# A change to a kernel

A Trainium2 kernel in raw Bass. Each change is traced through the code before it is run; then its result is given, and at the end why.

## The inputs

From the reference program:

~~~python
kernel_name = 'mk_hybrid_d1_jaxref_r8_65fd55'
~~~

The reference program's inputs, by name, type and shape:

~~~text
L0_attn_a_x: float32 [4, 1024, 128]
L0_attn_a_conv_w: float32 [128, 1, 4]
L0_attn_a_conv_b: float32 [128]
L0_attn_a_qk_w: float32 [256, 128]
L0_attn_a_v_w: float32 [256, 128]
L0_attn_a_g_w: float32 [256, 128]
L0_attn_a_g_b: float32 [256]
L0_attn_a_o_w: float32 [128, 256]
L0_attn_a_ln_g: float32 [128]
L0_attn_a_ln_b: float32 [128]
L0_attn_a_freqs: float32 [16, 16]
L0_attn_a_gamma: float32 [16, 1, 1]
L0_attn_b_Wq: float32 [128, 128]
L0_attn_b_Wk: float32 [128, 128]
L0_attn_b_Wv: float32 [128, 128]
L0_attn_b_Wo: float32 [128, 128]
L0_ffn_wqkv: float32 [2, 128, 1536]
L0_ffn_q_scale: float32 [2, 64]
L0_ffn_k_scale: float32 [2, 64]
L0_ffn_wo: float32 [2, 512, 128]
L0_ffn_ln_g: float32 [2, 128]
L0_ffn_ln_b: float32 [2, 128]
L0_ffn_w1: float32 [2, 128, 682]
L0_ffn_b1: float32 [2, 682]
L0_ffn_w2: float32 [2, 341, 128]
L0_ffn_b2: float32 [2, 128]
~~~

## The kernel

This version passes the check below. Parts that the changes do not touch are left out, as marked.

~~~python
import math
from contextlib import ExitStack
import concourse.bass as bass
from concourse import mybir
P = 128
NB, T = 4, 1024
NT = T // P
PAD = 4
EPS = 1e-5
F32 = mybir.dt.float32
BF16 = mybir.dt.bfloat16
ALU = mybir.AluOpType
ACT = mybir.ActivationFunctionType
AX_X = mybir.AxisListType.X
DEPTH = 2
NH, DH = 8, 64
INNER = NH * DH
NPAIR = NH // 2
WIN = 64
WK = P + WIN
HID_DIM = P * 4 * 2 // 3
NHC = 3
HC = -(-HID_DIM // NHC)
QUAD = 4
NQ = NH // QUAD
NSTEP = NB * NQ
LAG = 3
PR = 4
CT = 2
TABLES = CT + 1 + 10 * CT + 2
BH, BD = 16, 8
BG = 4
NG = NB * BH // BG
PARTS = 3
KS9 = PARTS * PARTS * BD
def hidden(j):
    return min(HC, HID_DIM - j * HC)
class Count:
    def __init__(self, sem, per, credit=0):
        self.sem, self.per, self.credit = sem, per, credit
    def at(self, g, k):
        return g * self.per + (self.credit + k)
def allocators(nc, ctx, prefix):
    def sb(name, shape, dt=F32):
        return ctx.enter_context(nc.sbuf_tensor(prefix + name, shape, dt))
    def ps(name, shape, dt=F32):
        return ctx.enter_context(nc.psum_tensor(prefix + name, shape, dt))
    def sem(name):
        return nc.alloc_semaphore(prefix + name)
    return sb, ps, sem
class Norm:
    N = 512
    def __init__(self, sb, sem, keep, chunks, banks, sq=None):
        self.keep, self.chunks, self.banks = keep, chunks, banks
        self.sq = sb("n_sq", [P, 2, self.N]) if sq is None else sq
        self.hc = sb("n_hc", [P, 2, self.N])
        self.rs = sb("n_rs", [P, 2, self.N])
        self.s_centred = sem("n_centred")
        self.s_squared = sem("n_squared")
        self.s_copied = sem("n_copied")
        self.s_var = sem("n_var")
        self.s_ln = sem("n_ln")
        self.s_rstd = sem("n_rstd")
        self.s_out = sem("n_out")
# ... lines 65 to 111 left out
def ffn_stage(nc, d, keep, stage):
    X, ident = keep["X"], keep["ident"]
    with nc.cleanup_on_exit(), ExitStack() as ctx:
        sb, ps, sem = allocators(nc, ctx, f"ffn{stage}_")
        Y = sb("Y", [P, 2, NB, PAD + T])
        U = sb("U", [P, NB, PAD + T])
        Wqkv = sb("Wqkv", [P, 3, INNER])
        Wo = sb("Wo", [P, NPAIR, P])
        W1 = sb("W1", [P, 2, NHC, HC])
        W2 = sb("W2", [HC, NHC, P])
        B1 = sb("B1", [HC, 2, NHC])
        B2 = sb("B2", [P, 1])
        LG = sb("LG", [P, 1])
        LB = sb("LB", [P, 1])
        QS = sb("QS", [P, 2, DH])
        rope = sb("rope", [P, 2, NT, 2, DH])
        rope0 = sb("rope0", [P, NT, 2, DH])
        masks = sb("masks", [P, NT, P], BF16)
        H1 = sb("H1", [P, NB, P])
        RAW = sb("RAW", [P, 2, 2, NH, DH])
        SQ = sb("SQ", [P, 2, NH, DH])
        SS = sb("SS", [P, 2 * NH])
        SC = sb("SC", [P, 2, 2 * NH])
        RN = sb("RN", [P, 2, 2 * NH])
        mhalf = sb("mhalf", [P, 2 * NH])
        T1 = sb("T1", [P, 2, 2, NH, DH])
        T2 = sb("T2", [P, 2, 2, NH, DH])
        QK = sb("QK", [P, 2, NPAIR, P])
        QT = sb("QT", [P, 2, NPAIR, 2, P])
        KT = sb("KT", [P, NB, NPAIR, WK])
        Vcur = sb("Vcur", [P, NB, INNER])
        Voff = sb("Voff", [P, NB, INNER])
        NM = sb("NM", [P, PR, QUAD])
        DEN = sb("DEN", [P, PR, QUAD])
        RDEN = sb("RDEN", [P, PR, QUAD])
        PB = sb("PB", [P, PR, QUAD, P])
        PT = sb("PT", [P, 2, QUAD, P])
        OT = sb("OT", [P, NPAIR, NB, P])
        H2 = sb("H2", [P, NB, P])
        HN = sb("HN", [P, NB * P])
        AG = sb("AG", [HC, 2, NHC, NB * P])
        proj_ps = [ps(f"proj{i}", [P, 512]) for i in range(2)]
        score_ps = [ps(f"score{i}", [P, 512]) for i in range(2)]
        turn_ps = [ps(f"turn{i}", [P, 512]) for i in range(2)]
        mlp_ps = [ps(f"mlp{i}", [P, 512]) for i in range(2)]
        norm = Norm(sb, sem, keep, NB * T // Norm.N, [proj_ps[0], proj_ps[1], score_ps[0], score_ps[1]],
                    sq=T1[:, 0, :, :, :].rearrange("p c h k -> p c (h k)"))
        SQ2, HC2, RS = norm.rs[:, 1, :], norm.hc[:, 0, :], norm.rs[:, 0, :]
        s_const, s_w, s_zero, s_scaled, s_added = (sem(n) for n in ("const", "w", "zero", "scaled", "added"))
        s_half = sem("half")
        count = lambda name, per, credit=0: Count(sem(name), per, credit)
        h1_low, h1_high = count("h1_low", 1), count("h1_high", 1)
        qk_proj, v_proj = count("qk_proj", 2 * NB), count("v_proj", NB, 1)
        raw = count("raw", 2 * NB)
        sumsq, clamped, rnorm = count("sumsq", NB, 1), count("clamped", NB, 1), count("rnorm", NB, 2)
        roped, rope_sum, qk = count("roped", NB, 2), count("rope_sum", NB), count("qk", NB, 2)
        qk_turned = count("qk_turned", 2 * NB, 1)
        qt, kshift, kt = count("qt", NB, 1), count("kshift", NB), count("kt", NB, NB)
        vshift, v_ready = count("vshift", NB), count("v_ready", NB, NB)
        scores, negmax, probs = count("scores", NSTEP, NSTEP), count("negmax", NSTEP), count("probs", NSTEP, 2)
        rden, normed = count("rden", NSTEP), count("normed", NSTEP)
        p_turned, pt = count("p_turned", NSTEP, PR), count("pt", NSTEP)
        o, ot = count("o", NSTEP, NSTEP), count("ot", NSTEP, 2)
        MLP_MM = 3 + 2 * NHC + 1
        mlp_mm = count("mlp_mm", MLP_MM, MLP_MM)
        u, h2 = count("u", 1), count("h2", 1)
        centred, squared = count("centred", 1), count("squared", 1)
        lnvar, rstd, hn = count("lnvar", 1), count("rstd", 1), count("hn", 2)
        gate, value = count("gate", NHC, 1), count("value", NHC)
        gelu, hid, ynext = count("gelu", 1), count("hid", 1), count("ynext", 1, NT)
        PROJ_USE = [("qt", 1), ("kt", 1), ("q", 2), ("k", 2), ("v", 2)]
        def proj_use(kind, b):
            place = next(i for i, use in enumerate(PROJ_USE) if use[0] == kind)
            return len(PROJ_USE) * (b - PROJ_USE[place][1]) + place
        def proj_bank(kind, b):
            return proj_ps[proj_use(kind, b) % 2]
        def wait_proj_bank(pe, kind, b, g):
            step, place = divmod(proj_use(kind, b) - 2, len(PROJ_USE))
            was, ahead = PROJ_USE[place]
            c = step + ahead
            if was in "qk":
                pe.wait_ge(raw.sem, raw.at(g, 2 * c + 1 + "qk".index(was)))
            elif was == "v":
                pe.wait_ge(v_ready.sem, v_ready.at(g, c + 1))
            elif was == "qt":
                pe.wait_ge(qt.sem, qt.at(g, c + 1))
            else:
                pe.wait_ge(kt.sem, kt.at(g, c + 1))
        MLP_AT = {(1, 0): 0, (1, 1): 1, (2, 0): 2, (2, 1): 3, (3, 0): 4, (3, 1): 5}
        def groups(eng, enter, attention, quad, mlp):
            def run(g, t, l, now, before, ahead):
                for b in range(NB):
                    if b == 2 and ahead:
                        attention("h1", 0, g + 1, t + 1, l)
                    for r in range(NQ):
                        if now or NQ * b + r < LAG:
                            quad(NQ * b + r, g, t, now, before)
                        name, to = (("turn", b + 1), ("proj", b + 2))[r]
                        if to < NB and now:
                            attention(name, to, g, t, l)
                        if to >= NB and ahead:
                            attention(name, to - NB, g + 1, t + 1, l)
                        if before and (b, r) in MLP_AT:
                            mlp(MLP_AT[b, r], g - 1, t - 1, l)
            with eng.Fori(0, DEPTH) as l:
                enter(l)
                g = l * NT
                attention("h1", 0, g, 0, l)
                attention("proj", 0, g, 0, l)
                attention("turn", 0, g, 0, l)
                attention("proj", 1, g, 0, l)
                run(g, 0, l, True, False, True)
                with eng.Fori(1, NT - 1) as t:
                    run(l * NT + t, t, l, True, True, True)
                run(l * NT + NT - 1, NT - 1, l, True, True, False)
                run(l * NT + NT, NT, l, False, True, False)
        def cols(t, late=0):
            return bass.ds(t * P + (PAD - late), P)
        NLOAD = 2 + 5 * NHC + 5 + 2
        block = ctx.enter_context(nc.Block())
        @block.sync
        def _(sp):
            sp.dma_start(masks[:, :, :], d["band"]).then_inc(s_const, 16)
            sp.wait_ge(s_zero, 2)
            with sp.Fori(0, DEPTH) as l:
                sp.wait_ge(ynext.sem, l * NT + NT)
                def load(dst, src):
                    sp.dma_start(dst, src).then_inc(s_w, 16)
                load(Wqkv[:, :, :], d["wqkv"][bass.ds(l, 1), :, :].rearrange("a k (c n) -> k (a c) n", c=3))
                load(Wo[:, :, :], d["wo"][bass.ds(l, 1), :, :].rearrange("a (q k) n -> k (a q) n", k=P))
                for j in range(NHC):
                    n = hidden(j)
                    for h in range(2):
                        at = h * HID_DIM + j * HC
                        load(W1[:, h, j, 0:n], d["w1"][bass.ds(l, 1), :, at:at + n].rearrange("a k n -> k (a n)"))
                        load(B1[0:n, h, j:j + 1], d["b1"][bass.ds(l, 1), at:at + n].rearrange("a n -> n a"))
                    load(W2[0:n, j, :], d["w2"][bass.ds(l, 1), j * HC:j * HC + n, :].rearrange("a k n -> k (a n)"))
                load(B2[:, :], d["b2"][bass.ds(l, 1), :].rearrange("a n -> n a"))
                load(LG[:, :], d["ln_g"][bass.ds(l, 1), :].rearrange("a n -> n a"))
                load(LB[:, :], d["ln_b"][bass.ds(l, 1), :].rearrange("a n -> n a"))
                load(QS[:, 0, :], d["q_scale"][bass.ds(l, 1), :].broadcast_to([P, DH]))
                load(QS[:, 1, :], d["k_scale"][bass.ds(l, 1), :].broadcast_to([P, DH]))
                load(rope0[:, :, :, :], d["rope"][0])
                sp.wait_ge(s_scaled, 3 * l + 1)
                load(rope0[:, :, :, :], d["rope"][1])
        @block.tensor
        def _(pe):
            norm.tensor(pe, lambda c: X[:, c * 512:(c + 1) * 512])
            pe.wait_ge(s_const, 16)
            pe.sem_inc(scores.sem, scores.credit)
            pe.sem_inc(v_proj.sem, v_proj.credit)
            pe.sem_inc(qk_turned.sem, qk_turned.credit)
            pe.sem_inc(p_turned.sem, p_turned.credit)
            pe.sem_inc(o.sem, o.credit)
            pe.sem_inc(mlp_mm.sem, mlp_mm.credit)
            def enter(l):
                pe.wait_ge(s_w, l * (16 * NLOAD) + 16 * NLOAD)
            def attention(name, n, g, t, l):
                if name == "proj":
                    b = n
                    if b == 0:
                        pe.wait_ge(h1_low.sem, h1_low.at(g, 1))
                        pe.wait_ge(h1_high.sem, h1_high.at(g, 1))
                    for c, kind in enumerate("qkv"):
                        wait_proj_bank(pe, kind, b, g)
                        done = v_proj if kind == "v" else qk_proj
                        pe.matmul(proj_bank(kind, b)[:, :], H1[:, b, :], Wqkv[:, c, :], start=True, stop=True)\
                          .then_inc(done.sem, 1)
                if name == "turn":
                    b = n
                    pe.wait_ge(qk.sem, qk.at(g, b + 1))
                    for c, kind in enumerate(("qt", "kt")):
                        wait_proj_bank(pe, kind, b, g)
                        bank = proj_bank(kind, b)
                        for p in range(NPAIR):
                            last = pe.transpose(bank[:, p * P:(p + 1) * P], QK[:, c, p, :], ident[:, :])
                        last.then_inc(qk_turned.sem, 1)
            def quad(n, g, t, now, before):
                if now:
                    s, b, r = n, n // NQ, n % NQ
                    if r == 0:
                        pe.wait_ge(qt.sem, qt.at(g, b + 1))
                        pe.wait_ge(kt.sem, kt.at(g, b + 1))
                    pe.wait_ge(probs.sem, probs.at(g, s - 1))
                    bank = score_ps[s % 2]
                    mask = masks[:, bass.ds(t, 1), :].broadcast_to([P, QUAD, P])
                    pe.matmul(bank[:, :], keep["identb"][:, :], mask, start=True, stop=True)
                    for i in range(QUAD):
                        p, e = (r * QUAD + i) // 2, i % 2
                        for w in range(2):
                            rows = slice(w * WIN, (w + 1) * WIN)
                            last = pe.matmul(bank[rows, i * P:(i + 1) * P], QT[:, b % 2, p, e, rows],
                                             KT[:, b, p, w * WIN:w * WIN + P], start=False,
                                             stop=True, skip_group_check=True)
                    last.then_inc(scores.sem, 1)
                s = n - (LAG - 1)
                if now if s >= 0 else before:
                    pe.wait_ge(normed.sem, normed.at(g, s + 1))
                    pe.wait_ge(ot.sem, ot.at(g, s - 1))
                    for i in range(QUAD):
                        last = pe.transpose(turn_ps[s % 2][:, i * P:(i + 1) * P], PB[:, s % PR, i, :], ident[:, :])
                    last.then_inc(p_turned.sem, 1)
                s = n - LAG
                if now if s >= 0 else before:
                    b, r = s % NSTEP // NQ, s % NQ
                    pe.wait_ge(pt.sem, pt.at(g, s + 1))
                    if r == 0:
                        pe.wait_ge(v_ready.sem, v_ready.at(g, s // NQ + 1))
                    for i in range(QUAD):
                        head, e = r * QUAD + i, i % 2
                        for w, V in enumerate((Voff, Vcur)):
                            at = (i // 2) * P + w * WIN
                            last = pe.matmul(turn_ps[s % 2][e * DH:(e + 1) * DH, at:at + WIN],
                                             V[:, b, head * DH:(head + 1) * DH],
                                             PT[:, s % 2, i, w * WIN:(w + 1) * WIN], start=True, stop=True)
                    last.then_inc(o.sem, 1)
            def mlp(n, g, t, l):
                bank = mlp_ps
                if n == 0:
                    pe.wait_ge(ot.sem, ot.at(g, NSTEP))
                    pe.wait_ge(gate.sem, gate.at(g - 1, NHC))
                    for p in range(NPAIR):
                        last = pe.matmul(bank[0][:, :], Wo[:, p, :], OT[:, p, :, :], start=(p == 0),
                                         stop=(p == NPAIR - 1))
                    last.then_inc(mlp_mm.sem, 1)
                if n == 1:
                    pe.wait_ge(h2.sem, h2.at(g, 1))
                    pe.wait_ge(ynext.sem, ynext.at(g - 1, 1))
                    pe.matmul(bank[1][:, :], keep["centre"][:, :], H2[:, :, :], start=True, stop=True)\
                      .then_inc(mlp_mm.sem, 1)
                if n == 2:
                    pe.wait_ge(squared.sem, squared.at(g, 1))
                    pe.wait_ge(u.sem, u.at(g, 1))
                    pe.matmul(bank[0][:, :], keep["mean"][:, :], SQ2, start=True, stop=True)\
                      .then_inc(mlp_mm.sem, 1)
                if n in (3, 4):
                    for j in ((0,) if n == 3 else range(1, NHC)):
                        if j == 0:
                            pe.wait_ge(hn.sem, hn.at(g, 2))
                            pe.wait_ge(centred.sem, centred.at(g, 1))
                            pe.wait_ge(lnvar.sem, lnvar.at(g, 1))
                        else:
                            pe.wait_ge(value.sem, value.at(g, j))
                        pe.matmul(bank[1][0:HC, :], W1[:, 0, j, :], HN[:, :], start=True, stop=True)\
                          .then_inc(mlp_mm.sem, 1)
                        if j:
                            pe.wait_ge(gate.sem, gate.at(g, j))
                        pe.matmul(bank[0][0:HC, :], W1[:, 1, j, :], HN[:, :], start=True, stop=True)\
                          .then_inc(mlp_mm.sem, 1)
                if n == 5:
                    pe.wait_ge(hid.sem, hid.at(g, 1))
                    pe.wait_ge(value.sem, value.at(g, NHC))
                    for j in range(NHC):
                        last = pe.matmul(bank[1][:, :], W2[:, j, :], AG[:, 0, j, :], start=(j == 0),
                                         stop=(j == NHC - 1))
                    last.then_inc(mlp_mm.sem, 1)
            groups(pe, enter, attention, quad, mlp)
        @block.scalar
        def _(act):
            norm.scalar(act)
            act.sem_inc(qt.sem, qt.credit)
            act.sem_inc(v_ready.sem, v_ready.credit)
            act.sem_inc(probs.sem, probs.credit)
            act.sem_inc(ot.sem, ot.credit)
            act.wait_ge(norm.s_out, norm.chunks)
            act.wait_ge(s_zero, 5)
            def enter(l):
                act.wait_ge(s_w, l * (16 * NLOAD) + 16 * NLOAD)
            def attention(name, n, g, t, l):
                if name == "h1":
                    act.wait_ge(ynext.sem, ynext.at(g - NT, 1))
                    act.wait_ge(v_proj.sem, v_proj.at(g, 0))
                    act.activation(H1[64:P, :, :], Y[64:P, bass.ds(l, 1), :, cols(t, 1)]
                                   .rearrange("p a b c -> p (a b) c"), ACT.Copy).then_inc(h1_high.sem, 1)
                if name == "proj":
                    b = n
                    act.wait_ge(sumsq.sem, sumsq.at(g, b))
                    act.wait_ge(roped.sem, roped.at(g, b - 1))
                    for c in range(2):
                        act.wait_ge(qk_proj.sem, qk_proj.at(g, 2 * b + c + 1))
                        bank = proj_bank("qk"[c], b)[:, :].rearrange("p (h e) -> p h e", e=DH)
                        act.activation(SQ[:, c, :, :], bank, ACT.Square)
                        act.activation(RAW[:, b % 2, c, :, :], bank, ACT.Copy).then_inc(raw.sem, 1)
                    act.wait_ge(v_proj.sem, v_proj.at(g, b + 1))
                    act.wait_ge(vshift.sem, vshift.at(g, b + 1))
                    bank = proj_bank("v", b)
                    act.activation(Vcur[:, b, :], bank[:, :], ACT.Copy)
                    act.activation(Voff[WIN:P, b, :], bank[0:WIN, :], ACT.Copy).then_inc(v_ready.sem, 1)
                if name == "turn":
                    b = n
                    act.wait_ge(qk_turned.sem, qk_turned.at(g, 2 * b + 1))
                    act.wait_ge(scores.sem, scores.at(g, NQ * (b - 1)))
                    bank = proj_bank("qt", b)[:, :].rearrange("p (q c) -> p q c", q=NPAIR)
                    act.activation(QT[0:DH, b % 2, :, 0, :], bank[0:DH], ACT.Copy)
                    act.activation(QT[DH:P, b % 2, :, 1, :], bank[DH:P], ACT.Copy).then_inc(qt.sem, 1)
            def quad(n, g, t, now, before):
                if now:
                    s = n
                    act.wait_ge(negmax.sem, negmax.at(g, s + 1))
                    act.wait_ge(p_turned.sem, p_turned.at(g, s - PR + 1))
                    for i in range(QUAD):
                        last = act.activation(PB[:, s % PR, i, :], score_ps[s % 2][:, i * P:(i + 1) * P],
                                              ACT.Exp, bias=NM[:, s % PR, i:i + 1],
                                              accum_out=DEN[:, s % PR, i:i + 1])
                    last.then_inc(probs.sem, 1)
                s = n - LAG
                if now if s >= 0 else before:
                    act.wait_ge(o.sem, o.at(g, s + 1))
                    if s == 0:
                        act.wait_ge(mlp_mm.sem, mlp_mm.at(g - 1, 1))
                    b, p = s % NSTEP // NQ, (s % NQ) * QUAD // 2
                    act.activation(OT[:, p:p + QUAD // 2, b, :],
                                   turn_ps[s % 2][:, 0:QUAD // 2 * P].rearrange("p (q c) -> p q c", c=P),
                                   ACT.Copy).then_inc(ot.sem, 1)
            def mlp(n, g, t, l):
                if n == 0:
                    act.wait_ge(u.sem, u.at(g, 1))
                    act.activation(H2[0:64, :, :], U[0:64, :, cols(t)], ACT.Copy)
                    act.activation(H2[64:P, :, :], U[64:P, :, cols(t, 1)], ACT.Copy).then_inc(h2.sem, 1)
                if n == 1:
                    act.wait_ge(centred.sem, centred.at(g, 1))
                    act.activation(SQ2, HC2, ACT.Square).then_inc(squared.sem, 1)
                if n == 2:
                    act.wait_ge(mlp_mm.sem, mlp_mm.at(g, 3))
                    act.activation(RS, mlp_ps[0][:, :], ACT.Ln, bias=keep["eps"][:, :]).then_inc(lnvar.sem, 1)
                    act.wait_ge(lnvar.sem, lnvar.at(g, 1))
                    act.activation(RS, RS, ACT.Exp, scale=-0.5).then_inc(rstd.sem, 1)
                if n in (3, 4):
                    for j in ((0,) if n == 3 else range(1, NHC)):
                        act.wait_ge(mlp_mm.sem, mlp_mm.at(g, 4 + 2 * j))
                        act.activation(AG[:, 0, j, :], mlp_ps[1][0:HC, :], ACT.Identity,
                                       bias=B1[:, 0, j:j + 1]).then_inc(value.sem, 1)
                if n == 4:
                    act.wait_ge(gate.sem, gate.at(g, NHC))
                    act.activation(AG[:, 1, :, :], AG[:, 1, :, :], ACT.Gelu).then_inc(gelu.sem, 1)
            groups(act, enter, attention, quad, mlp)
        @block.vector
        def _(dve):
            dve.memset(W1[:, :, :, :], 0.0).then_inc(s_zero, 1)
            dve.memset(W2[:, :, :], 0.0).then_inc(s_zero, 1)
            dve.memset(Y[:, :, :, 0:PAD], 0.0)
            dve.memset(U[:, :, 0:PAD], 0.0).then_inc(s_zero, 1)
            dve.memset(QT[:, :, :, :, :], 0.0)
            dve.memset(KT[:, :, :, :], 0.0).then_inc(s_zero, 1)
            dve.memset(B1[:, :, :], 0.0).then_inc(s_zero, 1)
            dve.memset(Vcur[:, :, :], 0.0)
            dve.memset(Voff[:, :, :], 0.0).then_inc(s_zero, 1)
            def fill(c, hc, rs):
                b, half = c // 2, c % 2
                return dve.tensor_tensor(Y[:, 0, b, PAD + half * 512:PAD + (half + 1) * 512], hc, rs, ALU.mult)
            norm.vector(dve, fill)
            dve.wait_ge(s_zero, 6)
            dve.wait_ge(norm.s_out, norm.chunks)
            for c in (sumsq, clamped, roped, qk, kt, gate, ynext):
                dve.sem_inc(c.sem, c.credit)
            def enter(l):
                dve.wait_ge(s_w, l * (16 * NLOAD) + 16 * (NLOAD - 1))
                spread = lambda a: a.unsqueeze(1).broadcast_to([P, NT] + list(a.shape[1:]))
                dve.tensor_tensor(rope[:, 0, :, :, :], rope0[:, :, :, :], spread(QS[:, :, :]), ALU.mult)\
                   .then_inc(s_scaled, 1)
                dve.wait_ge(s_w, l * (16 * NLOAD) + 16 * NLOAD)
                for h in range(2):
                    a, b = slice(32 * h, 32 * h + 32), slice(32 - 32 * h, 64 - 32 * h)
                    dve.tensor_tensor(rope[:, 1, :, :, a], rope0[:, :, :, a], spread(QS[:, :, b]), ALU.mult)\
                       .then_inc(s_scaled, 1)
                dve.wait_ge(s_scaled, 3 * l + 3)
            def attention(name, n, g, t, l):
                if name == "h1":
                    dve.wait_ge(ynext.sem, ynext.at(g - NT, 1))
                    dve.wait_ge(v_proj.sem, v_proj.at(g, 0))
                    dve.tensor_copy(H1[0:64, :, :], Y[0:64, bass.ds(l, 1), :, cols(t)]
                                    .rearrange("p a b c -> p (a b) c")).then_inc(h1_low.sem, 1)
                if name == "proj":
                    b = n
                    dve.wait_ge(v_ready.sem, v_ready.at(g - 1, b + 1))
                    dve.wait_ge(o.sem, o.at(g - 1, NQ * (b + 1)))
                    dve.tensor_copy(Voff[0:WIN, b, :], Vcur[WIN:P, b, :]).then_inc(vshift.sem, 1)
                    dve.wait_ge(kt.sem, kt.at(g - 1, b + 1))
                    dve.wait_ge(scores.sem, scores.at(g - 1, NQ * (b + 1)))
                    dve.tensor_copy(KT[:, b, :, 0:WIN], KT[:, b, :, P:WK]).then_inc(kshift.sem, 1)
                    dve.wait_ge(raw.sem, raw.at(g, 2 * b + 2))
                    dve.wait_ge(clamped.sem, clamped.at(g, b))
                    dve.reduce_sum(SS[:, :], SQ[:, :, :, :].rearrange("p c h e -> p (c h) e"), AX_X)\
                       .then_inc(sumsq.sem, 1)
                    tab = lambda k: rope[:, k, bass.ds(t, 1), :, :].rearrange("p a c e -> p (a c) e")
                    spread = lambda a: a.unsqueeze(2).broadcast_to([P, 2, NH, a.shape[-1]])
                    dve.wait_ge(qk.sem, qk.at(g, b - 1))
                    dve.tensor_tensor(T1[:, b % 2, :, :, :], RAW[:, b % 2, :, :, :], spread(tab(0)), ALU.mult)
                    dve.wait_ge(sumsq.sem, sumsq.at(g, b + 1))
                    dve.wait_ge(rnorm.sem, rnorm.at(g, b - 1))
                    dve.tensor_scalar(SC[:, b % 2, :], SS[:, :], 1e-24, None, ALU.max).then_inc(clamped.sem, 1)
                    for h in range(2):
                        a, c = slice(32 * h, 32 * h + 32), slice(32 - 32 * h, 64 - 32 * h)
                        last = dve.tensor_tensor(T2[:, b % 2, :, :, a], RAW[:, b % 2, :, :, c],
                                                 spread(tab(1)[:, :, a]), ALU.mult)
                    last.then_inc(roped.sem, 1)
                if name == "turn":
                    b = n
                    dve.wait_ge(rope_sum.sem, rope_sum.at(g, b + 1))
                    dve.wait_ge(rnorm.sem, rnorm.at(g, b + 1))
                    dve.wait_ge(qk_turned.sem, qk_turned.at(g, 2 * b))
                    dve.tensor_tensor(QK[:, :, :, :].rearrange("p c q (e k) -> p (c q e) k", k=DH),
                                      T1[:, b % 2, :, :, :].rearrange("p c h k -> p (c h) k"),
                                      RN[:, b % 2, :].unsqueeze(2).broadcast_to([P, 2 * NH, DH]), ALU.mult)\
                       .then_inc(qk.sem, 1)
                    dve.wait_ge(qk_turned.sem, qk_turned.at(g, 2 * b + 2))
                    dve.wait_ge(kshift.sem, kshift.at(g, b + 1))
                    dve.tensor_copy(KT[:, b, :, WIN:WK], proj_bank("kt", b)[:, :].rearrange("p (q c) -> p q c", q=NPAIR))\
                       .then_inc(kt.sem, 1)
            def quad(n, g, t, now, before):
                if now:
                    s = n
                    dve.wait_ge(scores.sem, scores.at(g, s + 1))
                    dve.tensor_reduce(NM[:, s % PR, :], score_ps[s % 2][:, :].rearrange("p (i k) -> p i k", i=QUAD),
                                      AX_X, ALU.max, negate=True).then_inc(negmax.sem, 1)
                s = n - 1
                if now if s >= 0 else before:
                    dve.wait_ge(probs.sem, probs.at(g, s + 1))
                    dve.reciprocal(RDEN[:, s % PR, :], DEN[:, s % PR, :]).then_inc(rden.sem, 1)
                s = n - (LAG - 1)
                if now if s >= 0 else before:
                    dve.wait_ge(p_turned.sem, p_turned.at(g, s + 1))
                    dve.tensor_copy(PT[:, s % 2, :, :].rearrange("p i k -> p (i k)"), turn_ps[s % 2][:, :])\
                       .then_inc(pt.sem, 1)
            def mlp(n, g, t, l):
                if n == 0:
                    dve.wait_ge(mlp_mm.sem, mlp_mm.at(g, 1))
                    dve.tensor_tensor(U[:, :, cols(t)], mlp_ps[0][:, :].rearrange("p (b c) -> p b c", b=NB),
                                      Y[:, bass.ds(l, 1), :, cols(t)].rearrange("p a b c -> p (a b) c"), ALU.add)\
                       .then_inc(u.sem, 1)
                if n == 1:
                    dve.wait_ge(mlp_mm.sem, mlp_mm.at(g, 2))
                    dve.tensor_copy(HC2, mlp_ps[1][:, :]).then_inc(centred.sem, 1)
                if n == 2:
                    dve.wait_ge(centred.sem, centred.at(g, 1))
                    dve.wait_ge(rstd.sem, rstd.at(g, 1))
                    dve.tensor_tensor(HN[:, :], HC2, RS, ALU.mult).then_inc(hn.sem, 1)
                    dve.wait_ge(hn.sem, hn.at(g, 1))
                    dve.tensor_scalar(HN[:, :], HN[:, :], LG[:, :], LB[:, :], ALU.mult, ALU.add)\
                       .then_inc(hn.sem, 1)
                if n in (3, 4):
                    for j in ((0,) if n == 3 else range(1, NHC)):
                        dve.wait_ge(mlp_mm.sem, mlp_mm.at(g, 5 + 2 * j))
                        dve.tensor_scalar(AG[:, 1, j, :], mlp_ps[0][0:HC, :], B1[:, 1, j:j + 1], None, ALU.add)\
                           .then_inc(gate.sem, 1)
                if n == 4:
                    dve.wait_ge(gelu.sem, gelu.at(g, 1))
                    dve.wait_ge(value.sem, value.at(g, NHC))
                    dve.tensor_tensor(AG[:, 0, :, :], AG[:, 0, :, :], AG[:, 1, :, :], ALU.mult).then_inc(hid.sem, 1)
                if n == 5:
                    other = l * -1 + 1
                    dve.wait_ge(mlp_mm.sem, mlp_mm.at(g, MLP_MM))
                    dve.scalar_tensor_tensor(
                        out=Y[:, bass.ds(other, 1), :, cols(t)].rearrange("p a b c -> p (a b) c"),
                        in0=mlp_ps[1][:, :].rearrange("p (b c) -> p b c", b=NB), scalar=B2[:, 0:1],
                        in1=U[:, :, cols(t)], op0=ALU.add, op1=ALU.add).then_inc(ynext.sem, 1)
            groups(dve, enter, attention, quad, mlp)
            dve.wait_ge(ynext.sem, ynext.at(DEPTH * NT - 1, 1))
            for b in range(NB):
# ... lines 571 to 574 left out
        def _(pool):
            pool.memset(mhalf[:, :], -0.5).then_inc(s_half, 1)
            pool.wait_ge(s_half, 1)
            pool.sem_inc(rnorm.sem, rnorm.credit)
            def attention(name, n, g, t, l):
                if name == "proj":
                    b = n
                    pool.wait_ge(clamped.sem, clamped.at(g, b + 1))
                    pool.tensor_tensor(RN[:, b % 2, :], SC[:, b % 2, :], mhalf[:, :], ALU.pow).then_inc(rnorm.sem, 1)
                    pool.wait_ge(roped.sem, roped.at(g, b + 1))
                    pool.tensor_tensor(T1[:, b % 2, :, :, :], T1[:, b % 2, :, :, :], T2[:, b % 2, :, :, :], ALU.add)\
                        .then_inc(rope_sum.sem, 1)
            def quad(n, g, t, now, before):
                s = n - 1
                if now if s >= 0 else before:
                    pool.wait_ge(rden.sem, rden.at(g, s + 1))
                    pool.tensor_tensor(PB[:, s % PR, :, :], PB[:, s % PR, :, :],
                                       RDEN[:, s % PR, :].unsqueeze(2).broadcast_to([P, QUAD, P]), ALU.mult)\
                        .then_inc(normed.sem, 1)
            groups(pool, lambda l: None, attention, quad, lambda *a: None)
def attn_a_stage(nc, d, keep):
    X, ident = keep["X"], keep["ident"]
    with nc.cleanup_on_exit(), ExitStack() as ctx:
        sb, ps, sem = allocators(nc, ctx, "attn_a_")
        XIN = sb("XIN", [P, NB * NT, P])
        XN = sb("XN", [P, NB, PAD + T])
# ... lines 601 to 615 left out
        XC = sb("XC", [P, T])
        SQ = sb("SQ", [P, T])
        RAW = sb("RAW", [P, T])
        RN = sb("RN", [P, T])
        Q = sb("Q", [P, PAD + T])
        A = sb("A", [P, T])
        G = sb("G", [P, T])
        M = sb("M", [P, T])
        OUT = sb("OUT", [P, CT, T])
# ... lines 625 to 629 left out
        count = lambda name, per, credit=0: Count(sem(name), per, credit)
# ... lines 631 to 639 left out
        NWA = 14
        block = ctx.enter_context(nc.Block())
        @block.sync
        def _(sp):
            for b in range(NB):
                sp.dma_start(XIN[:, b * NT:(b + 1) * NT, :], d["x"][b].rearrange("(t p) c -> p t c", p=P)).then_inc(s_x, 16)
            for n in ("ident", "centre", "mean", "eps", "identb"):
                sp.dma_start(keep[n][:, :], d[n]).then_inc(s_x, 16)
# ... lines 648 to 687 left out
            def product(banks, weights, source):
                for h in range(2):
                    last = pe.matmul(banks[h][:, :], weights, source[:, h * 512:(h + 1) * 512], start=True, stop=True)
                return last
# ... lines 692 to 719 left out
        def both(banks):
            return banks
# ... lines 722 to 733 left out
            def halves(dst, banks, func, **more):
                for h in range(2):
                    last = act.activation(dst[:, h * 512:(h + 1) * 512], banks[h][:, :], func, **more)
                return last
# ... lines 738 to 767 left out
        def _(dve):
# ... lines 769 to 771 left out
            def fill(c, hc, rs):
                b, half = c // 2, c % 2
                return dve.tensor_tensor(XN[:, b, PAD + half * 512:PAD + (half + 1) * 512], hc, rs, ALU.mult)
# ... lines 775 to 779 left out
            BIG = 1.5 * 2.0 ** 23
# ... lines 781 to 783 left out
                def done(ins):
                    nonlocal k
                    k += 1
                    ins.then_inc(s_trig, 1)
                    dve.wait_ge(s_trig, k)
# ... lines 789 to 880 left out
def wait(eng, sem, value):
    if not isinstance(value, int) or value > 0:
        eng.wait_ge(sem, value)
def attn_b_stage(nc, d, keep):
    X = keep["X"]
    with nc.cleanup_on_exit(), ExitStack() as ctx:
        sb, ps, sem = allocators(nc, ctx, "attn_b_")
        XN = sb("XN", [P, NB, T])
        XB = sb("XB", [P, T])
        W = sb("W", [P, 4, P])
# ... lines 891 to 894 left out
        R = sb("R", [P, T])
        RP = sb("RP", [P, 2, PARTS, T], BF16)
        VB = sb("VB", [P, NG, NT, BG, BD + 1])
        VQ = sb("VQ", [P, BG, NT, BD + 1])
        QS = sb("QS", [KS9 + PARTS, BG, T], BF16)
        KS = sb("KS", [KS9 + PARTS, BG, T], BF16)
        ones = sb("ones", [PARTS, BG, T], BF16)
        NX = sb("NX", [P, 2, 2, NT])
        NM = sb("NM", [P, 2, NT])
        NP = sb("NP", [P, 2, PARTS, NT], BF16)
        NR = sb("NR", [P, 2, NT])
        zeros = sb("zeros", [P, NT])
        MT = sb("MT", [PARTS * NT, 2, P], BF16)
        PT = sb("PT", [P, 4, T])
        OS = sb("OS", [BD + 1, 2, T])
        OA = sb("OA", [P, 2, T])
        DA = sb("DA", [P, 2, T])
# ... lines 912 to 914 left out
        qk_dram = nc.dram_tensor("attn_b_qk_parts", (2, PARTS, NB * P, T), BF16, kind="Internal").ap()
        o_dram = nc.dram_tensor("attn_b_o", (NB * BH, BD + 1, T), F32, kind="Internal").ap()
        norm = Norm(sb, sem, keep, NB * T // 512, [o_ps[0], o_ps[1], s1_ps[0], s1_ps[1]])
        s_w, s_set, s_zeros = sem("w"), sem("set"), sem("zeros")
        count = lambda name, per: Count(sem(name), per)
# ... lines 920 to 924 left out
        UNITS = 13
        TURN = 3
# ... lines 927 to 936 left out
        CHUNKS = [(i, c) for i in reversed(range(NT)) for c in range(i // 4 + 1)]
        SLOTS = [1, 1, 1, 1, 1, 1, 2, 2, 2, 1]
        assert len(CHUNKS) == UNITS - 1 and sum(SLOTS) == UNITS
        def over_groups(eng, step, last=NG):
            for h in range(BG):
                step(0, h, True, h >= 1, h >= 2)
            with eng.Fori(1, last) as n:
                for h in range(BG):
                    step(n, h, True, True, True)
        def over_sequences(eng, work):
            work(0)
            with eng.Fori(1, NB) as b:
                work(b)
        def chunk_keys(i, c):
            return c * 512, min((c + 1) * 512, (i + 1) * P)
        block = ctx.enter_context(nc.Block())
        @block.sync
        def _(sp):
# ... lines 955 to 962 left out
            def store_parts(b):
                for w in range(2):
                    sp.wait_ge(p3.sem, p3.at(b, w + 1))
                    sp.dma_start(qk_dram[w][:, bass.ds(b * P, P), :].rearrange("a c t -> c a t"), RP[:, w, :, :])\
                      .then_inc(s_parts_out[w], 16)
# ... lines 968 to 970 left out
            def load(n, h):
                rows = bass.ds(n * (BG * BD) + h * BD, BD)
                for a in range(PARTS):
                    at = slice(a * PARTS * BD, (a + 1) * PARTS * BD)
                    q = qk_dram[0][a, rows, :].unsqueeze(0).broadcast_to([PARTS, BD, T])
                    k = qk_dram[1][:, rows, :]
                    sp.dma_start(QS[at, h, :], q).then_inc(s_load[h], 16)
                    sp.dma_start(KS[at, h, :], k).then_inc(s_load[h], 16)
            for h in range(BG):
                load(0, h)
            def step(n, h, s1, turn, s2, ahead=True):
                k = (h - 1) % BG
                if turn:
                    sp.wait_ge(s1_read.sem, s1_read.at(n, UNITS * h + TURN + 1))
                    sp.dma_start(QS[KS9:KS9 + PARTS, k, :], MT[:, k % 2, :]).then_inc(s_rows[k], 16)
                if s2:
                    k = (h - 2) % BG
                    if ahead:
                        sp.wait_ge(s2_mm.sem, s2_mm.at(n, NT * (h - 1)))
                        load(n + (h - 2 - k) // BG + 1, k)
# ... lines 991 to 994 left out
            for h in range(BG):
                step(NG - 1, h, True, True, True, ahead=h < 2)
            step(NG, 0, False, True, True, ahead=False)
            step(NG, 1, False, False, True, ahead=False)
            for i in range(2):
                sp.wait_ge(s_stored[i], 16 * NG * BG // 2)
# ... lines 1001 to 1008 left out
        def _(pe):
# ... lines 1010 to 1028 left out
            def max_unit(n, h, u):
                i, c = CHUNKS[u if u < TURN else u - 1]
                lo, hi = chunk_keys(i, c)
                bank = s1_ps[(UNITS * h + u) % 2]
                wait(pe, s1_read.sem, s1_read.at(n, UNITS * h + u - 1))
                diagonal = hi == (i + 1) * P
                if diagonal:
                    pe.matmul(bank[:, hi - lo - P:hi - lo], keep["identb"][:, :], causal[:, 0, :], start=True,
                              stop=True)
                pe.matmul(bank[:, 0:hi - lo], QS[0:KS9, h, i * P:(i + 1) * P], KS[0:KS9, h, lo:hi],
                          start=not diagonal, stop=True, skip_group_check=True).then_inc(s1_mm.sem, 1)
            def turn_unit(n, h):
                bank = s1_ps[(UNITS * h + TURN) % 2]
                k = (h - 1) % BG
                wait(pe, s1_read.sem, s1_read.at(n, UNITS * h + TURN - 1))
                pe.wait_ge(parts.sem, parts.at(n, 4 * h))
                pe.matmul(bank[0:PARTS * NT, 0:P], NP[:, k % 2, :, :].rearrange("p a i -> p (a i)"),
                          keep["identb"][:, :], start=True, stop=True).then_inc(s1_mm.sem, 1)
# ... lines 1047 to 1059 left out
            def value_unit(n, h, j):
                k = (h - 2) % BG
                if j == 0:
                    wait(pe, o_read.sem, o_read.at(n, 2 * (h - 2)))
                    pe.wait_ge(vq.sem, vq.at(n, h - 1))
                pe.wait_ge(probs.sem, probs.at(n, NT * (h - 2) + j + 1))
                for half in range(j // 4, 2):
                    lo, hi = max(j * P, half * 512), (half + 1) * 512
                    last = pe.matmul(o_ps[half][0:BD + 1, lo - half * 512:512], VQ[:, k, j, :],
                                     PT[:, j % 4, lo - j * P:hi - j * P], start=(j == 0), stop=(j % 4 == 3),
                                     skip_group_check=True)
                last.then_inc(pv.sem, 1)
            def step(n, h, s1, turn, s2):
                if s1:
                    pe.wait_ge(s_load[h], 96 * (n + 1))
# ... lines 1075 to 1078 left out
                for slot, units in enumerate(SLOTS):
                    if s2 and slot < NT:
                        exp_unit(n, h, slot)
                    for u in range(u, u + units):
                        if u == TURN:
                            if turn:
                                turn_unit(n, h)
                            elif s1:
# ... lines 1087 to 1090 left out
                    u += 1
                    if s2 and slot >= 2:
                        value_unit(n, h, slot - 2)
            over_groups(pe, step)
# ... lines 1095 to 1105 left out
        def _(act):
            norm.scalar(act)
            def split(b):
                for w in range(2):
                    act.wait_ge(rsum.sem, rsum.at(b, w + 1))
                    wait(act, s_parts_out[w], 16 * b)
                    act.activation(RP[:, w, 0, :], R[:, :], ACT.Copy).then_inc(p1.sem, 1)
                    act.wait_ge(r1.sem, r1.at(b, w + 1))
                    act.activation(RP[:, w, 1, :], R[:, :], ACT.Copy).then_inc(p2.sem, 1)
            over_sequences(act, split)
            def step(n, h, s1, turn, s2):
                if not s2:
                    return
                def copy_out(half):
                    act.wait_ge(pv.sem, pv.at(n, NT * (h - 2) + 4 * half + 4))
                    if half == 0:
                        wait(act, s_stored[h % 2], 32 * n + 16 * (h // 2 - 1))
                    act.activation(OS[:, h % 2, half * 512:(half + 1) * 512], o_ps[half][0:BD + 1, :], ACT.Copy)\
                       .then_inc(o_read.sem, 1)
# ... lines 1125 to 1136 left out
        def _(dve):
# ... lines 1138 to 1173 left out
            dve.wait_ge(v_copied.sem, NB)
            def step(n, h, s1, turn, s2):
                if s1:
                    wait(dve, pv.sem, pv.at(n, NT * (h - 3)))
# ... lines 1178 to 1183 left out
                for u in range(UNITS):
                    bank = s1_ps[(UNITS * h + u) % 2]
                    if u == TURN:
                        if turn:
                            k = (h - 1) % BG
                            dve.wait_ge(s1_mm.sem, s1_mm.at(n, UNITS * h + u + 1))
# ... lines 1190 to 1195 left out
                    elif s1:
                        i, c = CHUNKS[u if u < TURN else u - 1]
                        lo, hi = chunk_keys(i, c)
                        dve.wait_ge(s1_mm.sem, s1_mm.at(n, UNITS * h + u + 1))
# ... lines 1200 to 1220 left out
        def _(pool):
            pool.memset(zeros[:, :], 0.0).then_inc(s_zeros, 1)
            pool.wait_ge(norm.s_out, norm.chunks)
            def fetch(b):
                wait(pool, v_mm.sem, v_mm.at(b, 0))
                pool.tensor_copy(XB[:, :], XN[:, bass.ds(b, 1), :].rearrange("p a t -> p (a t)")).then_inc(xb.sem, 1)
            over_sequences(pool, fetch)
            pool.wait_ge(s_zeros, 1)
            def step(n, h, s1, turn, s2):
                i = h % 2
                pool.wait_ge(maxima.sem, maxima.at(n, h + 1))
# ... lines 1232 to 1243 left out
def output_stage(nc, out, keep):
    X, ident = keep["X"], keep["ident"]
    with nc.cleanup_on_exit(), ExitStack() as ctx:
        sb, ps, sem = allocators(nc, ctx, "out_")
        O = sb("O", [P, NB * NT, P])
        bank = [ps(f"bank{i}", [P, 512]) for i in range(4)]
        s_turned, s_copied, s_stored = sem("turned"), sem("copied"), sem("stored")
        N = NB * NT // 4
        block = ctx.enter_context(nc.Block())
        @block.tensor
        def _(pe):
            for n in range(N):
                if n >= 4:
                    pe.wait_ge(s_copied, n - 3)
                for i in range(4):
                    at = (4 * n + i) * P
                    last = pe.transpose(bank[n % 4][:, i * P:(i + 1) * P], X[:, at:at + P], ident[:, :])
                last.then_inc(s_turned, 1)
        @block.vector
        def _(dve):
            for n in range(N):
                dve.wait_ge(s_turned, n + 1)
                dve.tensor_copy(O[:, 4 * n:4 * n + 4, :].rearrange("p t c -> p (t c)"), bank[n % 4][:, :])\
                   .then_inc(s_copied, 1)
        @block.sync
        def _(sp):
            for n in range(N):
                sp.wait_ge(s_copied, n + 1)
                b, t = n // 2, n % 2 * 4
                sp.dma_start(out[b, t * P:(t + 4) * P, :].rearrange("(t p) c -> p t c", p=P),
                             O[:, 4 * n:4 * n + 4, :]).then_inc(s_stored, 16)
            sp.wait_ge(s_stored, 16 * N)
def network(nc, d, out):
    part = lambda name: {k[len(name) + 1:]: v for k, v in d.items() if k.startswith(name + "_")}
    shared = part("shared")
    with ExitStack() as ctx:
        sb = lambda name, shape, dt=F32: ctx.enter_context(nc.sbuf_tensor(name, shape, dt))
        keep = {"X": sb("X", [P, NB * T]), "ident": sb("ident", [P, P]), "identb": sb("identb", [P, P], BF16),
                "mean": sb("mean", [P, P]), "centre": sb("centre", [P, P]), "eps": sb("eps", [P, 1])}
        attn_a_stage(nc, {**shared, **part("attn_a")}, keep)
        ffn_stage(nc, {**shared, **part("ffn")}, keep, 0)
        attn_b_stage(nc, {**shared, **part("attn_b")}, keep)
        ffn_stage(nc, {**shared, **part("ffn")}, keep, 1)
        output_stage(nc, out, keep)
def causal_masks(np):
    low = np.tril(np.ones((P, P), bool))
    return np.where(np.stack([low, low.T], 1), 0.0, -3e38)
def band_masks(np):
    q = np.arange(P)[:, None]
    k = np.arange(P)[None, :] - WIN + q // WIN * WIN
    m = np.repeat(np.where((k <= q) & (q <= k + WIN), 0.0, -3e38)[:, None, :], NT, 1)
    m[:, 0, :] = np.where(k >= 0, m[:, 0, :], -3e38)
    return m
def xpos_tables(np):
    half = np.arange(0, DH, 2, dtype=np.float32)
    inv_freq = np.float32(1.0) / np.float32(10000.0) ** (half / np.float32(DH))
    t = np.arange(T, dtype=np.float32)
    freqs = (t[:, None] * inv_freq[None, :]).astype(np.float64)
    base = ((half + np.float32(0.4 * DH)) / np.float32(1.4 * DH)).astype(np.float64)
    scale = base[None, :] ** ((t - T // 2) / (WIN // 2)).astype(np.float64)[:, None]
    out = np.zeros((2, T, 2, DH))
    for i, s in enumerate((8.0 * scale, 1.0 / scale)):
        out[0, :, i] = np.concatenate([np.cos(freqs) * s] * 2, 1)
        out[1, :, i] = np.concatenate([-np.sin(freqs) * s, np.sin(freqs) * s], 1)
    return out.reshape(2, NT, P, 2, DH).transpose(0, 2, 1, 3, 4).astype(np.float32)
def rope_tables(np):
    dim = np.arange(0, BD, 2, dtype=np.float32)
    inv_freq = np.float32(1.0) / np.float32(10000.0) ** (dim / np.float32(BD))
    angle = (np.arange(T, dtype=np.float32)[None, :] * inv_freq[:, None]).astype(np.float64)
    angle = np.tile(np.repeat(angle, 2, 0), (BH, 1))
    sign = np.where(np.arange(P) % 2, 1.0, -1.0)[:, None]
    cos, sin = np.cos(angle), np.sin(angle) * sign
    s = 1.0 / np.sqrt(np.float64(BD))
    return np.stack([cos * s, sin * s, cos, sin], 1).astype(np.float32)
def kernel(**inputs):
# ... lines 1319 to 1363 left out
    for name, value in arrays.items():
        feeds[f"in_{name}_dram"] = np.ascontiguousarray(value)
        d[name] = nc.dram_tensor(f"in_{name}_dram", value.shape, mybir.dt.from_np(value.dtype),
                                 kind="ExternalInput").ap()
    out = nc.dram_tensor("out_0_dram", (NB, T, P), F32, kind="ExternalOutput").ap()
    network(nc, d, out)
    return run_bass_kernel_spmd(nc, [feeds], core_ids=[0]).results[0]["out_0_dram"]
~~~

## The check

Each version is built for the chip and then run in the instruction-level simulator with its race detector on. The run must end, and the outputs must be finite and agree with the reference within bounds. A version can fail by a data race, a semaphore race, a deadlock, NaN or inf, wrong values, a read of memory that it has not written, or a refusal by the build. The simulator fills memory that was never written with NaN and refuses most reads of bytes that still belong to an earlier tile. The race detector takes semaphore waits and drains, with what follows from them, as order. Queue order serves between TensorE's matmuls and transposes, except in the row-tile case below; on another engine it does not order a compute instruction's write after an earlier compute instruction's read, whatever the distance. It also counts as data races, when nothing orders them, two engines on one PSUM bank and 32-partition quadrant, reads included; two matmuls from different row tiles of one tiling mode into one bank and quadrant; and two Pool instructions in which different Q7 cores both read or both write the same 16 partitions, the cores being counted from each operand's start partition. A wait on an engine's compute instruction covers its earlier compute instructions. Most reads of SBUF or PSUM bytes last written under another tensor's name are refused, padding included.

## Change 1, to the kernel above

~~~diff
--- before.py
+++ after.py
@@ -166,7 +166,7 @@
         sumsq, clamped, rnorm = count("sumsq", NB, 1), count("clamped", NB, 1), count("rnorm", NB, 2)
         roped, rope_sum, qk = count("roped", NB, 2), count("rope_sum", NB), count("qk", NB, 2)
         qk_turned = count("qk_turned", 2 * NB, 1)
-        qt, kshift, kt = count("qt", NB, 1), count("kshift", NB), count("kt", NB, NB)
+        qt, kshift, kt = count("qt", NB, 2), count("kshift", NB), count("kt", NB, NB)
         vshift, v_ready = count("vshift", NB), count("v_ready", NB, NB)
         scores, negmax, probs = count("scores", NSTEP, NSTEP), count("negmax", NSTEP), count("probs", NSTEP, 2)
         rden, normed = count("rden", NSTEP), count("normed", NSTEP)
@@ -179,7 +179,7 @@
         lnvar, rstd, hn = count("lnvar", 1), count("rstd", 1), count("hn", 2)
         gate, value = count("gate", NHC, 1), count("value", NHC)
         gelu, hid, ynext = count("gelu", 1), count("hid", 1), count("ynext", 1, NT)
-        PROJ_USE = [("qt", 1), ("kt", 1), ("q", 2), ("k", 2), ("v", 2)]
+        PROJ_USE = [("q", 2), ("k", 2), ("v", 2), ("qt", 1), ("kt", 1)]
         def proj_use(kind, b):
             place = next(i for i, use in enumerate(PROJ_USE) if use[0] == kind)
             return len(PROJ_USE) * (b - PROJ_USE[place][1]) + place
@@ -201,25 +201,26 @@
         def groups(eng, enter, attention, quad, mlp):
             def run(g, t, l, now, before, ahead):
                 for b in range(NB):
-                    if b == 2 and ahead:
-                        attention("h1", 0, g + 1, t + 1, l)
                     for r in range(NQ):
                         if now or NQ * b + r < LAG:
                             quad(NQ * b + r, g, t, now, before)
-                        name, to = (("turn", b + 1), ("proj", b + 2))[r]
-                        if to < NB and now:
-                            attention(name, to, g, t, l)
-                        if to >= NB and ahead:
-                            attention(name, to - NB, g + 1, t + 1, l)
+                        for name, to in (("proj", b + 2), ("turn", b + 1)) if r == 0 else ():
+                            if to < NB and now:
+                                attention(name, to, g, t, l)
+                            if to >= NB and ahead:
+                                attention(name, to - NB, g + 1, t + 1, l)
                         if before and (b, r) in MLP_AT:
                             mlp(MLP_AT[b, r], g - 1, t - 1, l)
+                    if b == 1 and ahead:
+                        attention("h1", 0, g + 1, t + 1, l)
             with eng.Fori(0, DEPTH) as l:
                 enter(l)
                 g = l * NT
                 attention("h1", 0, g, 0, l)
                 attention("proj", 0, g, 0, l)
+                attention("first", 0, g, 0, l)
+                attention("proj", 1, g, 0, l)
                 attention("turn", 0, g, 0, l)
-                attention("proj", 1, g, 0, l)
                 run(g, 0, l, True, False, True)
                 with eng.Fori(1, NT - 1) as t:
                     run(l * NT + t, t, l, True, True, True)
@@ -277,6 +278,9 @@
                         done = v_proj if kind == "v" else qk_proj
                         pe.matmul(proj_bank(kind, b)[:, :], H1[:, b, :], Wqkv[:, c, :], start=True, stop=True)\
                           .then_inc(done.sem, 1)
+                if name == "first":
+                    pe.wait_ge(raw.sem, raw.at(g, 2))
+                    pe.wait_ge(v_ready.sem, v_ready.at(g, 1))
                 if name == "turn":
                     b = n
                     pe.wait_ge(qk.sem, qk.at(g, b + 1))
~~~

### Trace

1. The hunks in order.
 - `qt` credit goes from 1 to 2 (semaphore `qt`, incremented by ACT at start).
 - `PROJ_USE` becomes q, k, v (two ahead), then qt, kt (one ahead). It sets bank parity for `proj_ps[0]`/`[1]` and every wait in `wait_proj_bank`.
 - `run`: at r == 0 each engine now does `proj b+2`, then `turn b+1`. Nothing is done at r == 1. `h1` for g+1 moves to the end of b == 1.
 - Layer prologue: proj 0, `first`, proj 1, turn 0.
 - PE gains a `first` branch that waits on `raw` and `v_ready`.

2. Bank numbering by hand. `proj_use` gives q,b = 5(b-2), k one more, v two more, qt,b = 5(b-1)+3 and kt,b = 5(b-1)+4. In issue order:
 - proj 2 = 0,1,2; turn 1 = 3,4; proj 3 = 5,6,7; turn 2 = 8,9.
 - Proj 0 of g+1 = 10,11,12; turn 3 = 13,14; proj 1 of g+1 = 15,16,17; turn 0 of g+1 = 18,19.

 A tile has 20 uses, so parity carries over. The numbering matches the new issue order only where proj 0 of g+1 really is issued before turn 3.

3. Waits produced (use minus 2):
 - q,b waits `qt.at(g, b-1)`.
 - k,b waits `kt.at(g, b-1)`.
 - v,b waits `raw.at(g, 2b+1)`.
 - qt,b has place 1 ("k") with c = b+1, hence `raw.at(g, 2b+4)`.
 - kt,b has place 2 ("v") with c = b+1, hence `v_ready.at(g, b+2)`.

4. Is the credit of 2 consistent? Proj 0 at g = 0 waits `qt.at(0,-1)` = 0+2-1 = 1, and ACT has put 2 in. Proj 1 waits `qt.at(0,0)` = 2, also met. Quad 0 waits `qt.at(0,1)` = 3, after turn 0. The `kt` credit of 4 gives 3 for `kt.at(0,-1)` and 4 for proj 1. These counts are sound.

5. Does the prologue skip uses safely? Proj 0 takes -10,-9,-8 on banks 0,1,0. Uses -7,-6 are absent. Proj 1 takes -5,-4,-3 on banks 1,0,1.
 - Bank 1 was last read for k,0 and bank 0 for v,0.
 - `pe.wait_ge(raw.sem, raw.at(g, 2))` and `pe.wait_ge(v_ready.sem, v_ready.at(g, 1))` cover both.
 - v,1 on bank 1 waits raw 3, so q,1 has been read.
 - Turn 0 (-2,-1, banks 0,1) waits raw 4 and `v_ready.at(0,2)`.

 Every reuse is covered.

6. Do the other engines follow the moved order on rings of two? Take proj 2 at b = 0, slot 0.
 - ACT waits `roped.at(g,1)` before writing RAW slot 0, so tile 0's T2 products are done.
 - DVE waits `qk.at(g,1)` before rewriting T1 slot 0, and turn 0 came earlier on DVE.
 - `rnorm.at(g,1)` guards SC. DVE's `clamped` increment follows its qk wait, and Pool waits on it before writing RN.
 - T2 slot 0 was read by Pool's add, and DVE's turn 0 waited `rope_sum`.

 No overlap appears here.

7. Middle tile, ahead True: can DVE's proj reach a wait that PE has not issued yet?
 - Proj 0 of g+1 runs after quad 4 and waits `o.at(g,2)`. PE's quad 4 issues o for s = 1, the second.
 - Proj 1 of g+1 after quad 6 waits `o.at(g,4)`, and quad 6 issues s = 3.
 - Proj 2 of g+1 after the next tile's quad 0 waits `o` 6, and s = -3 is step 5.
 - Proj 3 after quad 2 needs 8, and s = -1 is step 7.

 All are issued beforehand.

8. `h1` moved to the end of b == 1 waits `v_proj.at(g+1,0)`, i.e. all four v matmuls of g. Proj 3 was issued at b = 1, r = 0, before it. H1 is therefore free, and PE waits both h1 semaphores before proj 0.

9. Turn 3, middle tile. At b = 2, r = 0 proj 4, which is (g+1, 0), goes first. The qt wait is `raw.at(g,10)` = 8g+10, which is the second raw increment of g+1's proj 0. ACT issues that proj before its own turn 3, so this is met for g = 0..6.

10. Turn 3 in the layer's last tile: what supplies the same wait? `run(l * NT + NT - 1, NT - 1, l, True, True, False)` has g = 7, now True, ahead False.
 - At b = 2, r = 0 the pair is (proj, 4), (turn, 3).
 - `if to >= NB and ahead:` skips proj 4, while `if to < NB and now:` runs turn 3.
 - PE computes proj_use("qt",3) = 13 and divmod(11,5) = (2,1), so was = k, c = 4. It waits `raw.at(7, 10)` = 56+10 = 66.
 - `raw` has credit 0 and ACT adds two per proj. Tiles 0..7 with four projs each give 64, and none remain in layer 0.

11. Can layer 1 supply the missing two? ACT's proj 0 of g = 8 lies after ACT's turn 3 of g = 7. That turn waits `qk_turned.at(7,7)`, which is 56+1+7 = 64. PE has added 1+56+6 = 63, and the 64th comes from the qt transposes behind the blocked wait. So ACT waits on PE and PE waits on ACT. DVE likewise stops at `qk_turned.at(7,8)`. No other printed line increments `raw`.

12. The kt wait behind it has the same fault: `v_ready.at(7,5)` = 28+4+5 = 37, against 4+32 = 36 at most. It confirms the pattern but is never reached.

13. Would bank reuse at the layer boundary matter? Use 14 (kt,3) is on bank 0, and g = 8's q,0 also takes bank 0. PE waits `h1_low`, a DVE instruction later than the kt copy, which covers it. Bank 1 is covered by `h1_high` on ACT. It would be clean if reached.

14. Weighing. The prologue, the rings and tiles 0 to 6 show no unordered access. In the first FFN stage, layer 0, tile 7, turn 3, PE waits for `raw` 66 while the reachable count is 64. ACT, which would raise it, stands behind PE's transposes. This holds on every schedule and comes before any output. The forecast is a deadlock at the end of the first layer.

Verdict before the run: it deadlocks (chance of passing: 3 in 100).

### Result

The version deadlocked.

~~~text
DeadlockException: Deadlock detected!
simulate(): machine quiescent with 14 timeline(s) still parked — deadlock:
  Core 0: PE waits for ACT, ACT waits for PE.
  The program has branches, so an instruction said to be still to come may never run.
  Core 0: PE is stuck at I-1913 (Matmult, kernel.py:291): ffn0_raw (Sem117) is 64 and must be >= 66. ACT I-2241 (Activation, kernel.py:398) adds 1 on each pass of its loop, and ACT is stuck in that loop at I-2841; 23 more instructions would add to it.
  Core 0: ACT is stuck at I-2841 (RegisterAlu, just before kernel.py:409): ffn0_qk_turned (Sem124) is 63 and must be >= 64. PE I-976 (Matmult, kernel.py:291) adds 1 on each pass of its loop, and PE is stuck in that loop at I-1913; 23 more instructions would add to it.
  Core 0: DVE is stuck at I-3825 (EventSemaphore, just before kernel.py:523): ffn0_qk_turned (Sem124) is 63 and must be >= 65. PE I-976 (Matmult, kernel.py:291) adds 1 on each pass of its loop, and PE is stu
~~~

## Trying a fix

Step 10 found it: PE's wait for `ffn0_raw` 66 against 64 is `raw.at(7, 10)` in turn 3. ACT's and DVE's waits, `ffn0_qk_turned` 63 against 64 and 65, are step 11's cycle. Step 12's `v_ready` count needs the same cure.

~~~diff
--- before.py
+++ after.py
@@ -285,6 +285,11 @@
                     b = n
                     pe.wait_ge(qk.sem, qk.at(g, b + 1))
+                    tail = isinstance(t, int) and t == NT - 1 and b == NB - 1
                     for c, kind in enumerate(("qt", "kt")):
-                        wait_proj_bank(pe, kind, b, g)
+                        if tail:
+                            was = (kt, qt)[c]
+                            pe.wait_ge(was.sem, was.at(g, b))
+                        else:
+                            wait_proj_bank(pe, kind, b, g)
                         bank = proj_bank(kind, b)
                         for p in range(NPAIR):
~~~

With no proj 0 ahead, banks 1 and 0 were last used by kt,2 and qt,2. The new waits, `kt.at(7, 3)` = 35 and `qt.at(7, 3)` = 33, are reached by turn 2's copies, so both reuses are ordered and the cycle goes. The branch relies on a loop's `t` not being a Python integer equal to `NT - 1`. The layer boundary, covered by `h1_low` and `h1_high`, has not run yet; a fault hidden there is the main risk. Chance of passing: 89 in 100.

The patched version passed the check.

The pass confirms that the two waits end the deadlock and that the layer boundary, not reached before, is clean in the simulator; the patched version was not run on a chip. It cures the fault: each wait names the bank's real last reader, `kt` for bank 1 and `qt` for bank 0. It keeps the whole reordering, and every other turn keeps its computed wait. No other printed place needs mending.

## Why change 1 failed

A wait may name only work that is done without the waiter passing that wait. `PROJ_USE` numbers the bank uses as if each turn 3 followed the next tile's proj 0, which the peeled `run` call with `ahead` False omits.

Before the change qt,3 and kt,3 looked back to proj 3's k and v, such as `raw.at(g, 8)`, work of the same tile, which always exists.

On a chip (not run) the same wait can never be met: the Trainium skill's "Debugging Trainium Hangs" lists unsatisfiable semaphore waits as a hang cause.

The trace in hindsight. Steps 10 and 11 decided it, and the message prints their counts. A phrase in step 1 is false: "Nothing is done at r == 1". Only the attention calls leave r == 1; `quad(NQ * b + r, ...)` and `mlp` still run there. Nothing later rests on it: the quads that step 7 names all run at r == 0, and its count of two `o` increments by quad 4 includes the one that quad 3 issues at r == 1.

Step 12's second fault recounts as 37 against 36; the patched version does not have it, since its `tail` branch replaces that wait too.

To carry over. When a reordering makes a wait name work of the next iteration, evaluate that wait in the last iteration, where the look-ahead is switched off, and count the increments that arrive without the waiter passing it.
